# Recommendation model: embedding lookups, pairwise dot products and a three-layer MLP

A Trainium2 kernel in raw Bass, and a series of changes to it. Each change is traced through the code, then its result is given.

The batch of 2048 is handled as 16 tiles of 128 samples, and each `step` overlaps the lookup of one tile, the pair products of the tile before it and the MLP of the tile before that. The gpsimd engine gathers embedding rows by indirect DMA, while five tables of 1000 rows are kept on chip as three bf16 parts and looked up by one-hot matmuls. The tensor engine turns seven groups of features into `xt`, forms pair products in four units in `pgram`, and runs the MLP through `pmix` and `ph1`. The vector and scalar engines share the PSUM copies, the splitting of tables through `stage`, `rest` and `parts`, and the activations. Semaphores carry every order between engines, with most counts derived from the tile, group, unit or table number.

## The inputs

The reference program's inputs, by name, type and shape:

~~~text
r_dense_features: float32 [2048, 128]
ids: int32 [2048, 26]
tbl_0: float32 [1250, 128]
tbl_1: float32 [1250, 128]
tbl_2: float32 [125000, 128]
tbl_3: float32 [1000, 128]
tbl_4: float32 [1000, 128]
tbl_5: float32 [1000, 128]
tbl_6: float32 [12500, 128]
tbl_7: float32 [1250, 128]
tbl_8: float32 [1000, 128]
tbl_9: float32 [1250, 128]
tbl_10: float32 [1000, 128]
tbl_11: float32 [1000, 128]
tbl_12: float32 [1250, 128]
tbl_13: float32 [12500, 128]
tbl_14: float32 [1250, 128]
tbl_15: float32 [12500, 128]
tbl_16: float32 [1000, 128]
tbl_17: float32 [1250, 128]
tbl_18: float32 [1000, 128]
tbl_19: float32 [1250, 128]
tbl_20: float32 [12500, 128]
tbl_21: float32 [1000, 128]
tbl_22: float32 [1000, 128]
tbl_23: float32 [12500, 128]
tbl_24: float32 [1250, 128]
tbl_25: float32 [12500, 128]
W_top1: float32 [607, 512]
b_top1: float32 [512]
W_top2: float32 [512, 256]
b_top2: float32 [256]
W_top3: float32 [256, 1]
~~~

## The kernel

This version passes the check below.

~~~python
from contextlib import ExitStack
import numpy as np
import concourse.bass as bass
from concourse import mybir
F32 = mybir.dt.float32
F16 = mybir.dt.float16
BF16 = mybir.dt.bfloat16
I32 = mybir.dt.int32
ALU = mybir.AluOpType
ACT = mybir.ActivationFunctionType
B, D, NF = 2048, 128, 27
NE = NF - 1
P = 128
TILES = B // P
SLOTS = 32
NJ = NF - 1
Q, G = 4, P // 4
N1, N2 = 512, 256
PER_GROUP = 4
GROUPS = [range(a, min(a + PER_GROUP, NF)) for a in range(0, NF, PER_GROUP)]
NG = len(GROUPS)
VOCAB = [1250, 1250, 125000, 1000, 1000, 1000, 12500, 1250, 1000, 1250, 1000, 1000, 1250, 12500, 1250,
         12500, 1000, 1250, 1000, 1250, 12500, 1000, 1000, 12500, 1250, 12500]
VS = 1000
VC = 8
VP = VS // VC
IN_GROUP = [0, 1, 1, 1, 1, 1, 0]
LOOKUPS = sum(IN_GROUP)
HOT_GROUP = [g for g, n in enumerate(IN_GROUP) for _ in range(n)]
AHEAD = 3
RING = 2 * LOOKUPS
assert 2 * LOOKUPS % RING == 0
def place_features():
    looked = [f for f, v in enumerate(VOCAB) if v == VS][:LOOKUPS]
    rest = [-1] + [f for f in range(NE) if f not in looked]
    slots, order = [], iter(looked)
    for group, n in zip(GROUPS, IN_GROUP):
        for c in range(len(group)):
            slots.append((next(order) if c >= len(group) - n else rest.pop(0)) + 1)
    return slots, looked
SLOT_FEATURE, LOOKED = place_features()
FETCHED = [f for f in SLOT_FEATURE if f == 0 or f - 1 not in LOOKED]
GRAM_AT = [1, 2, 4, 5]
UNITS = 4
UG = G // UNITS
BG = UG // 2
RECTS = []
_at = 0
for _s in range(0, NJ, 3):
    _c = min(3, NJ - _s)
    RECTS.append((_s, _c, min(_s + 3, NJ), _at))
    _at += _c * RECTS[-1][2]
PAIRS = _at
KP = -(-PAIRS // P)
K1, K2 = KP + 1, N1 // P
M1, M2 = N1 // P, N2 // P
LOADS = 7
def pair_rows():
    rows = np.full(KP * P, -1, np.int64)
    for s, c, r, off in RECTS:
        for a in range(c):
            for i in range(r):
                j = s + a + 1
                if i < j:
                    x, y = sorted((SLOT_FEATURE[i], SLOT_FEATURE[j]))
                    rows[off + a * r + i] = D + x * NF - x * (x + 1) // 2 + y - x - 1
    return rows
def build(nc, dense, ids, ids_t, tables, w1p, w1a, w1b, b1, w2, b2, w3, out):
    with ExitStack() as ctx:
        def sb(name, shape, dt=F32):
            return ctx.enter_context(nc.sbuf_tensor(name, shape, dt))
        def sem(name):
            return ctx.enter_context(nc.semaphore(name))
        ident = sb("ident", [P, P])
        ids_sb = sb("ids_sb", [P, 2, NE], I32)
        emb = sb("emb", [P, 2, len(FETCHED), D])
        ids_all = sb("ids_all", [P, 2, LOOKUPS, P], I32)
        ids_16 = sb("ids_16", [P, 2, LOOKUPS, P], F16)
        row_of = sb("row_of", [P, VC, P], F16)
        stage = sb("stage", [P, 2, VC, D])
        rest = sb("rest", [P, 2, VC, D])
        parts = sb("parts", [P, LOOKUPS, 3, VC, D], BF16)
        onehot = sb("onehot", [P, RING, VC, P], BF16)
        xt = sb("xt", [P, 2, G, Q, SLOTS])
        dense_t = sb("dense_t", [P, 2, P])
        blocks = sb("blocks", [P, 2, G, NJ])
        turned = sb("turned", [P, NJ, SLOTS])
        pairs = sb("pairs", [P, 2, KP * P])
        pairs_t = sb("pairs_t", [P, KP, P])
        h1 = sb("h1", [P, M1, P])
        h2 = sb("h2", [P, M2, P])
        y_sb = sb("y_sb", [1, 2, P])
        w1_sb = sb("w1_sb", [P, K1, N1])
        w1b_sb = sb("w1b_sb", [P, N1])
        w2_sb = sb("w2_sb", [P, K2, N2])
        w3_sb = sb("w3_sb", [P, M2])
        b1_sb = sb("b1_sb", [P, M1])
        b2_sb = sb("b2_sb", [P, M2])
        pt = [ctx.enter_context(nc.psum_tensor(f"pt{k}", [P, PER_GROUP, P], F32)) for k in range(2)]
        pgram = ctx.enter_context(nc.psum_tensor("pgram", [P, 4, 512], F32))
        pmix = ctx.enter_context(nc.psum_tensor("pmix", [P, 512], F32))
        ph1 = ctx.enter_context(nc.psum_tensor("ph1", [P, M1, P], F32))
        ppairs = pmix[:, 0:KP * P].rearrange("p (k s) -> p k s", k=KP)
        ph2 = pmix[:, 0:N2].rearrange("p (m s) -> p m s", m=M2)
        py = pmix[0:1, KP * P:KP * P + P]
        s_zero = sem("s_zero")
        s_ident = sem("s_ident")
        s_weights = sem("s_weights")
        s_pads = sem("s_pads")
        s_w1 = sem("s_w1")
        s_ids = [sem(f"s_ids{k}") for k in range(2)]
        s_dense = [sem(f"s_dense{k}") for k in range(2)]
        s_ids_all = [sem(f"s_ids_all{k}") for k in range(2)]
        s_stage = [sem(f"s_stage{k}") for k in range(2)]
        s_row_of = sem("s_row_of")
        s_16 = sem("s_16")
        s_part = [sem(f"s_part{k}") for k in range(3)]
        s_rest = sem("s_rest")
        s_hot = sem("s_hot")
        s_rows = [[sem(f"s_rows{k}_{g}") for g in range(NG)] for k in range(2)]
        s_go = sem("s_go")
        s_turned = sem("s_turned")
        s_xt = sem("s_xt")
        s_dt = sem("s_dt")
        s_gram = sem("s_gram")
        s_blk = [sem("s_blk_dve"), sem("s_blk_act")]
        s_flip = sem("s_flip")
        s_pick = [sem("s_pick_dve"), sem("s_pick_act")]
        s_pp = sem("s_pp")
        s_pe = sem("s_pe")
        s_l1 = sem("s_l1")
        s_r1 = sem("s_r1")
        s_l2 = sem("s_l2")
        s_r2 = sem("s_r2")
        s_l3 = sem("s_l3")
        s_y = sem("s_y")
        s_out = [sem("s_out0"), sem("s_out1")]
        block = ctx.enter_context(nc.Block())
        def fetched(group):
            return [SLOT_FEATURE[slot] for slot in group if SLOT_FEATURE[slot] in FETCHED]
        def steps(eng, step):
            step(0, 0, True, False, False)
            step(0, 1, True, True, False)
            step(1, 0, True, True, True)
            step(1, 1, True, True, True)
            with eng.Fori(2, TILES // 2 - 1) as i:
                step(i, 0, True, True, True)
                step(i, 1, True, True, True)
            step(TILES // 2 - 1, 0, True, True, True)
            step(TILES // 2 - 1, 1, True, True, True)
            step(TILES // 2, 0, False, True, True)
            step(TILES // 2, 1, False, False, True)
        def following(i, k):
            if isinstance(i, int) and 2 * i + k == TILES - 1:
                return None
            return i + (k + 1) // 2, (k + 1) % 2
        def back(i, k, n):
            return i + (k - n) // 2, (k - n) % 2
        def wait(eng, s, value):
            if not isinstance(value, int) or value > 0:
                eng.wait_ge(s, value)
        @block.sync
        def _(sp):
            def load(i, k):
                if not isinstance(i, int) or i > 0:
                    sp.wait_ge(s_turned, NG * (2 * i + k - 1))
                sp.dma_start(ids_sb[:, k, :], ids[bass.ts(2 * i + k, P), :]).then_inc(s_ids[k], 16)
                sp.dma_start(emb[:, k, 0, :], dense[bass.ts(2 * i + k, P), :]).then_inc(s_dense[k], 16)
                sp.dma_start(ids_all[:, k, :, :], ids_t[:, bass.ts(2 * i + k, P)].partition_broadcast(P)
                             ).then_inc(s_ids_all[k], 16)
            def load_table(n):
                if n >= 2:
                    sp.wait_ge(s_part[2], n - 1)
                sp.dma_start(stage[0:VP, n % 2, :, :],
                             tables[LOOKED[n]].rearrange("(p c) d -> p c d", c=VC)).then_inc(s_stage[n % 2], 16)
            def store(i, k):
                sp.wait_ge(s_y, 2 * i + k + 1)
                sp.dma_start(out[bass.ts(2 * i + k, P), :].rearrange("s o -> o s"),
                             y_sb[:, k, :]).then_inc(s_out[k], 16)
            load(0, 0)
            for n in range(2):
                load_table(n)
            load(0, 1)
            for n in range(2, LOOKUPS):
                load_table(n)
            loads = [(w1_sb[:, 0:KP, :], w1p.rearrange("(c p) n -> p c n", p=P)),
                     (w1_sb[:, KP, :], w1a), (w1b_sb[:], w1b),
                     (w2_sb[:], w2.rearrange("(c p) n -> p c n", p=P)),
                     (w3_sb[:], w3), (b1_sb[:], b1), (b2_sb[:], b2)]
            assert len(loads) == LOADS
            for dst, src in loads:
                sp.dma_start(dst, src).then_inc(s_weights, 16)
            load(1, 0)
            load(1, 1)
            store(0, 0)
            with sp.Fori(2, TILES // 2) as i:
                load(i, 0)
                store(i - 2, 1)
                load(i, 1)
                store(i - 1, 0)
            store(TILES // 2 - 2, 1)
            store(TILES // 2 - 1, 0)
            store(TILES // 2 - 1, 1)
            for s in s_out:
                sp.wait_ge(s, 16 * (TILES // 2))
        @block.gpsimd
        def _(pool):
            pool.memset(ident[:], 0.0).then_inc(s_zero, 1)
            pool.wait_ge(s_zero, 1)
            pool.affine_select(out=ident[:], in_=ident[:], compare_op=ALU.not_equal, fill=1.0, base=0,
                               pattern=[[-1, P]], channel_multiplier=1).then_inc(s_ident, 1)
            pool.iota(row_of[:], pattern=[[1, VC], [0, P]], base=0, channel_multiplier=VC,
                      allow_small_or_imprecise_dtypes=True).then_inc(s_row_of, 1)
            def gather(i, k):
                pool.wait_ge(s_ids[k], 16 * (i + 1))
                pool.sem_inc(s_go, 1)
                for g, group in enumerate(GROUPS):
                    if not isinstance(i, int) or i > 0:
                        pool.wait_ge(s_turned, NG * (2 * i + k - 2) + g + 1)
                        pool.sem_inc(s_go, 1)
                    for f in fetched(group):
                        if f:
                            pool.indirect_dma_start(
                                out=emb[:, k, FETCHED.index(f), :], out_offset=None, in_=tables[f - 1],
                                in_offset=bass.IndirectOffsetOnAxis(ap=ids_sb[:, k, f - 1:f], axis=0),
                            ).then_inc(s_rows[k][g], 16)
            gather(0, 0)
            gather(0, 1)
            with pool.Fori(1, TILES // 2) as i:
                gather(i, 0)
                gather(i, 1)
        @block.tensor
        def _(pe):
            def turn(i, k, g):
                n = NG * k + g
                rows = fetched(GROUPS[g])
                pe.wait_ge(s_rows[k][g], 16 * sum(f > 0 for f in rows) * (i + 1))
                if g == 0:
                    pe.wait_ge(s_dense[k], 16 * (i + 1))
                wait(pe, s_xt, NG * 2 * i + n - 1)
                for c, f in enumerate(rows):
                    last = pe.transpose(pt[n % 2][:, c, :], emb[:, k, FETCHED.index(f), :], ident[:])
                for c in range(IN_GROUP[g]):
                    table = sum(IN_GROUP[:g]) + c
                    n_hot = LOOKUPS * k + table
                    pe.wait_ge(s_hot, 2 * LOOKUPS * i + n_hot + 1)
                    if isinstance(i, int) and (i, k) == (0, 0):
                        pe.wait_ge(s_part[2], table + 1)
                    for part in range(3):
                        for v in range(VC):
                            last = pe.matmul(pt[n % 2][:, len(rows) + c, :], parts[0:VP, table, part, v, :],
                                             onehot[0:VP, n_hot % RING, v, :],
                                             start=(part == 0 and v == 0), stop=(part == 2 and v == VC - 1))
                last.then_inc(s_turned, 1)
            def gram(i, k, u):
                if u == 0:
                    pe.wait_ge(s_xt, NG * (2 * i + k + 1))
                for s in s_blk:
                    wait(pe, s, UNITS * (2 * i + k) + u - 1)
                for c in range(UG):
                    bank = 2 * (u % 2) + c // BG
                    at = (c % BG) * Q * NJ
                    four = xt[:, k, u * UG + c, :, :]
                    last = pe.matmul(pgram[:, bank, at:at + Q * NJ], four.rearrange("p q f -> p (q f)"),
                                     four[:, :, 1:NF], start=True, stop=True)
                last.then_inc(s_gram, 1)
            def turn_pairs(i, k):
                for s in s_pick:
                    pe.wait_ge(s, 2 * i + k + 1)
                wait(pe, s_y, 2 * i + k)
                for c in range(KP):
                    last = pe.transpose(ppairs[:, c, :], pairs[:, k, bass.ts(c, P)], ident[:])
                last.then_inc(s_pp, 1)
            def layer1(i, k):
                pe.wait_ge(s_pe, 2 * i + k + 1)
                pe.wait_ge(s_dt, 2 * i + k + 1)
                if isinstance(i, int) and (i, k) == (0, 0):
                    pe.wait_ge(s_weights, 16 * LOADS)
                    pe.wait_ge(s_w1, 1)
                for m in range(M1):
                    for c in range(K1):
                        rhs = pairs_t[:, c, :] if c < KP else dense_t[:, k, :]
                        last = pe.matmul(ph1[:, m, :], w1_sb[:, c, bass.ts(m, P)], rhs,
                                         start=(c == 0), stop=(c == K1 - 1))
                last.then_inc(s_l1, 1)
            def layer2(i, k):
                pe.wait_ge(s_r1, 2 * i + k + 1)
                for m in range(M2):
                    for c in range(K2):
                        last = pe.matmul(ph2[:, m, :], w2_sb[:, c, bass.ts(m, P)], h1[:, c, :],
                                         start=(c == 0), stop=(c == K2 - 1))
                last.then_inc(s_l2, 1)
            def layer3(i, k):
                pe.wait_ge(s_r2, 2 * i + k + 1)
                for c in range(M2):
                    last = pe.matmul(py, w3_sb[:, c:c + 1], h2[:, c, :], start=(c == 0), stop=(c == M2 - 1))
                last.then_inc(s_l3, 1)
            def step(i, k, tile, gram_, mlp):
                for g in range(NG):
                    if tile:
                        turn(i, k, g)
                    if mlp and g == 1:
                        turn_pairs(*back(i, k, 2))
                    if gram_ and g in GRAM_AT:
                        gram(*back(i, k, 1), GRAM_AT.index(g))
                    if mlp and g == 3:
                        layer1(*back(i, k, 2))
                    if mlp and g == 5:
                        layer2(*back(i, k, 2))
                    if mlp and g == 6:
                        layer3(*back(i, k, 2))
            pe.wait_ge(s_ident, 1)
            pe.wait_ge(s_pads, 3)
            steps(pe, step)
        def copy_blocks(eng, copy, i, k, u, half):
            eng.wait_ge(s_gram, UNITS * (2 * i + k) + u + 1)
            if u == 0:
                wait(eng, s_flip, 2 * i + k - 1)
            for q in (2 * half, 2 * half + 1):
                rows = slice(SLOTS * q, SLOTS * q + SLOTS)
                src = pgram[rows, 2 * (u % 2):2 * (u % 2) + 2, 0:BG * Q * NJ]
                src = src.rearrange("p b (c q j) -> p b c q j", c=BG, q=Q)[:, :, :, q, :]
                dst = blocks[rows, k, u * UG:(u + 1) * UG, :].rearrange("p (b c) j -> p b c j", b=2)
                last = copy(dst, src)
            last.then_inc(s_blk[half], 1)
        def pick(eng, copy, i, k, rects, engine):
            eng.wait_ge(s_flip, 2 * i + k + 1)
            wait(eng, s_pp, 2 * i + k - 1)
            for s, c, r, off in rects:
                last = copy(pairs[:, k, off:off + c * r].rearrange("p (c r) -> p c r", c=c),
                            turned[:, s:s + c, 0:r])
            last.then_inc(s_pick[engine], 1)
        @block.vector
        def _(dve):
            def copy(dst, src):
                return dve.tensor_copy(dst, src)
            def split_tables(g):
                for n in [n for n in range(LOOKUPS) if HOT_GROUP[n] == g]:
                    dve.wait_ge(s_part[0], n + 1)
                    dve.tensor_tensor(rest[0:VP, n % 2, :, :], stage[0:VP, n % 2, :, :],
                                      parts[0:VP, n, 0, :, :], ALU.subtract).then_inc(s_rest, 1)
                    dve.wait_ge(s_part[1], n + 1)
                    dve.tensor_tensor(parts[0:VP, n, 2, :, :], rest[0:VP, n % 2, :, :],
                                      parts[0:VP, n, 1, :, :], ALU.subtract).then_inc(s_part[2], 1)
            def make_hot(i, k, g):
                for c in range(IN_GROUP[g]):
                    table = sum(IN_GROUP[:g]) + c
                    used = table - RING
                    pair, parity = back(i, k, -(used // LOOKUPS))
                    if not isinstance(i, int) or 2 * pair + parity >= 0:
                        dve.wait_ge(s_turned, NG * (2 * pair + parity) + HOT_GROUP[used % LOOKUPS] + 1)
                    n_hot = LOOKUPS * k + table
                    dve.tensor_tensor(onehot[0:VP, n_hot % RING, :, :],
                                      ids_16[0:VP, k, table, :].unsqueeze(1).to_broadcast([VP, VC, P]),
                                      row_of[0:VP, :, :],
                                      ALU.is_equal).then_inc(s_hot, 1)
            def flip(i, k):
                for s in s_blk:
                    dve.wait_ge(s, UNITS * (2 * i + k + 1))
                for s in s_pick:
                    wait(dve, s, 2 * i + k)
                dve.transpose(turned[:], blocks[:, k, :, :].rearrange("p g j -> p j g")).then_inc(s_flip, 1)
            def copy_dense(i, k):
                dve.wait_ge(s_xt, NG * (2 * i + k + 1))
                wait(dve, s_l1, 2 * i + k - 1)
                copy(dense_t[:, k, :].rearrange("p (q g) -> p q g", q=Q),
                     xt[:, k, :, :, 0].rearrange("p g q -> p q g")).then_inc(s_dt, 1)
            def relu2(i, k):
                dve.wait_ge(s_l2, 2 * i + k + 1)
                wait(dve, s_l3, 2 * i + k)
                for m in range(M2):
                    last = dve.tensor_scalar(h2[:, m, :], ph2[:, m, :], b2_sb[:, m:m + 1], 0.0, ALU.add, ALU.max)
                last.then_inc(s_r2, 1)
            def put_y(i, k):
                dve.wait_ge(s_l3, 2 * i + k + 1)
                wait(dve, s_out[k], 16 * i)
                copy(y_sb[:, k, :], py).then_inc(s_y, 1)
            def step(i, k, tile, gram, mlp):
                first = isinstance(i, int) and (i, k) == (0, 0)
                if first:
                    dve.wait_ge(s_16, 1)
                    for g in range(AHEAD):
                        split_tables(g)
                        make_hot(i, k, g)
                for g in range(NG):
                    if tile and g + AHEAD < NG:
                        if first:
                            split_tables(g + AHEAD)
                        make_hot(i, k, g + AHEAD)
                    elif tile and following(i, k):
                        if g + AHEAD == NG:
                            dve.wait_ge(s_16, 2 * i + k + 2)
                        make_hot(*following(i, k), g + AHEAD - NG)
                    if gram and g in GRAM_AT:
                        copy_blocks(dve, copy, *back(i, k, 1), GRAM_AT.index(g), 0)
                    if mlp and g == 5:
                        relu2(*back(i, k, 2))
                    if gram and g == 6:
                        if isinstance(i, int) and (i, k) == (0, 1):
                            dve.wait_ge(s_weights, 16 * LOADS)
                            dve.tensor_tensor(w1_sb[:, KP, :], w1_sb[:, KP, :], w1b_sb[:],
                                              ALU.add).then_inc(s_w1, 1)
                        flip(*back(i, k, 1))
                        pick(dve, copy, *back(i, k, 1), RECTS[0::2], 0)
                        copy_dense(*back(i, k, 1))
                    if mlp and g == 6:
                        put_y(*back(i, k, 2))
            dve.memset(xt[:, :, :, :, NF:SLOTS].rearrange("p k g q f -> p (k g q) f"), 0.0).then_inc(s_pads, 1)
            for k in range(2):
                dve.memset(pairs[:, k, PAIRS:KP * P], 0.0).then_inc(s_pads, 1)
            dve.wait_ge(s_row_of, 1)
            steps(dve, step)
        @block.scalar
        def _(act):
            def copy(dst, src):
                return act.activation(dst, src, ACT.Copy)
            def copy_pairs(i, k):
                act.wait_ge(s_pp, 2 * i + k + 1)
                wait(act, s_l1, 2 * i + k)
                copy(pairs_t[:], ppairs).then_inc(s_pe, 1)
            def relu1(i, k):
                act.wait_ge(s_l1, 2 * i + k + 1)
                wait(act, s_l2, 2 * i + k)
                for m in range(M1):
                    last = act.activation(h1[:, m, :], ph1[:, m, :], ACT.Relu, bias=b1_sb[:, m:m + 1])
                last.then_inc(s_r1, 1)
            def round_table(n):
                act.wait_ge(s_stage[n % 2], 16 * (n // 2 + 1))
                copy(parts[0:VP, n, 0, :, :], stage[0:VP, n % 2, :, :]).then_inc(s_part[0], 1)
                act.wait_ge(s_rest, n + 1)
                copy(parts[0:VP, n, 1, :, :], rest[0:VP, n % 2, :, :]).then_inc(s_part[1], 1)
            def shrink_ids(i, k):
                act.wait_ge(s_ids_all[k], 16 * (i + 1))
                wait(act, s_hot, LOOKUPS * (2 * i + k - 1))
                copy(ids_16[:, k, :, :], ids_all[:, k, :, :]).then_inc(s_16, 1)
            def copy_group(i, k, g):
                group = GROUPS[g]
                act.wait_ge(s_turned, NG * (2 * i + k) + g + 1)
                if g == 0 and (not isinstance(i, int) or i > 0):
                    act.wait_ge(s_gram, UNITS * (2 * i + k - 1))
                    act.wait_ge(s_dt, 2 * i + k - 1)
                copy(xt[:, k, :, :, group[0]:group[-1] + 1].rearrange("p g q f -> p q g f"),
                     pt[(NG * k + g) % 2][:, 0:len(group), :].rearrange("p f (q g) -> p q g f", q=Q)
                     ).then_inc(s_xt, 1)
            def step(i, k, tile, gram, mlp):
                if isinstance(i, int) and (i, k) == (0, 0):
                    shrink_ids(0, 0)
                for g in range(NG):
                    if tile and g == 2 and following(i, k):
                        shrink_ids(*following(i, k))
                    if isinstance(i, int) and (i, k) == (0, 0):
                        for table in range(LOOKUPS):
                            if HOT_GROUP[table] == g + AHEAD or g == 0 and HOT_GROUP[table] < AHEAD:
                                round_table(table)
                    if tile:
                        copy_group(i, k, g)
                    if mlp and g == 1:
                        copy_pairs(*back(i, k, 2))
                    if gram and g in GRAM_AT:
                        copy_blocks(act, copy, *back(i, k, 1), GRAM_AT.index(g), 1)
                    if mlp and g == 3:
                        relu1(*back(i, k, 2))
                    if gram and g == 6:
                        pick(act, copy, *back(i, k, 1), RECTS[1::2], 1)
            steps(act, step)
def kernel(**inputs):
    import concourse.bacc as bacc
    from concourse.bass_utils import run_bass_kernel_spmd
    w1 = np.asarray(inputs["W_top1"])
    rows = pair_rows()
    w1p = np.zeros((KP * P, N1), w1.dtype)
    w1p[rows >= 0] = w1[rows[rows >= 0]]
    arrays = {
        "dense": inputs["r_dense_features"], "ids": inputs["ids"],
        "ids_t": np.asarray(inputs["ids"])[:, LOOKED].T,
        **{f"tbl_{f}": inputs[f"tbl_{f}"] for f in range(NE)},
        "w1p": w1p, "w1a": w1[0:D], "w1b": w1[w1.shape[0] - D:],
        "b1": np.asarray(inputs["b_top1"]).reshape(M1, P).T,
        "w2": inputs["W_top2"], "b2": np.asarray(inputs["b_top2"]).reshape(M2, P).T,
        "w3": np.asarray(inputs["W_top3"]).reshape(M2, P).T,
    }
    arrays = {n: np.ascontiguousarray(a) for n, a in arrays.items()}
    nc = bacc.Bacc("TRN2", target_bir_lowering=False, num_devices=1)
    aps = {n: nc.dram_tensor(n, a.shape, mybir.dt.from_np(a.dtype), kind="ExternalInput").ap()
           for n, a in arrays.items()}
    out = nc.dram_tensor("out", (B, 1), F32, kind="ExternalOutput").ap()
    build(nc, aps["dense"], aps["ids"], aps["ids_t"], [aps[f"tbl_{f}"] for f in range(NE)], aps["w1p"], aps["w1a"],
          aps["w1b"], aps["b1"], aps["w2"], aps["b2"], aps["w3"], out)
    return run_bass_kernel_spmd(nc, [arrays], core_ids=[0]).results[0]["out"]
~~~

## The check

Each version is built for the chip and then run in the instruction-level simulator with its race detector on. The run must end, and the outputs must be finite and agree with the reference within bounds. A version can fail by a data race (a PSUM bank conflict among them), a semaphore race, a deadlock, NaN or inf, wrong values, a read of memory that it has not written, or a refusal by the build. The simulator fills memory that was never written with NaN and refuses most reads of bytes that still belong to an earlier tile.

## Change 1, to the kernel above

~~~diff
--- before.py
+++ after.py
@@ -336,9 +336,12 @@
                 return dve.tensor_copy(dst, src)
             def split_tables(g):
                 for n in [n for n in range(LOOKUPS) if HOT_GROUP[n] == g]:
-                    dve.wait_ge(s_part[0], n + 1)
-                    dve.tensor_tensor(rest[0:VP, n % 2, :, :], stage[0:VP, n % 2, :, :],
-                                      parts[0:VP, n, 0, :, :], ALU.subtract).then_inc(s_rest, 1)
+                    for m in ([0] if n == 0 else []) + ([n + 1] if n + 1 < LOOKUPS else []):
+                        dve.wait_ge(s_part[0], m + 1)
+                        if m >= 2:
+                            dve.wait_ge(s_part[2], m - 1)
+                        dve.tensor_tensor(rest[0:VP, m % 2, :, :], stage[0:VP, m % 2, :, :],
+                                          parts[0:VP, m, 0, :, :], ALU.subtract).then_inc(s_rest, 1)
                     dve.wait_ge(s_part[1], n + 1)
                     dve.tensor_tensor(parts[0:VP, n, 2, :, :], rest[0:VP, n % 2, :, :],
                                       parts[0:VP, n, 1, :, :], ALU.subtract).then_inc(s_part[2], 1)
~~~

The vector engine's `split_tables` now forms `rest` for table `n + 1` ahead of the last part of table `n`, with table 0 formed first. Two things are to be checked: whether each `s_part[0]` wait in `split_tables` can be met by `round_table` in its printed order, and whether a half of `rest` is overwritten only after both of its readers have finished.

`LOOKUPS` is 5, so `rest` is formed for m = 0 and 1 (both with n = 0), then 2, 3 and 4. `round_table(m)` raises `s_part[0]` to m + 1 once `round_table(m - 1)` has passed `act.wait_ge(s_rest, n + 1)` and `s_part[1]`'s copy; `rest` m - 1 was formed earlier. Refilling `stage` for m = 2, 3, 4 needs `s_part[2]` at 1, 2, 3, which the last parts of tables 0, 1, 2 give before those subtracts. Tables 3 and 4 are rounded at scalar groups 1 and 2, behind `copy_group` of groups 0 and 1. Those need `turn` of group 0, which uses no one-hot, and of group 1, which uses table 0, already split. Every `s_part[0]` wait is met.

Half m % 2 of `rest` last held table m - 2. Its readers are the scalar copy that raises `s_part[1]` and the vector subtract that raises `s_part[2]`, which itself waits for that copy. `dve.wait_ge(s_part[2], m - 1)` guards m = 2, 3, 4; m = 0 and 1 are first uses. Both readers have finished.

Verdict: it passes the check.

Result: the version passed the check.

## Change 2, to the kernel above

~~~diff
--- before.py
+++ after.py
@@ -170,7 +170,7 @@
                              ).then_inc(s_ids_all[k], 16)
             def load_table(n):
                 if n >= 2:
-                    sp.wait_ge(s_part[2], n - 1)
+                    sp.wait_ge(s_rest, n - 1)
                 sp.dma_start(stage[0:VP, n % 2, :, :],
                              tables[LOOKED[n]].rearrange("(p c) d -> p c d", c=VC)).then_inc(s_stage[n % 2], 16)
             def store(i, k):
~~~

`load_table` now waits on `s_rest` instead of `s_part[2]`, at the same count, before it refills a half of `stage`. Two things are to be checked: whether `s_rest` at `n - 1` implies that the scalar engine's copy in `round_table` has finished reading that half, and whether it implies that the vector engine's subtract into `rest` has too.

Half n % 2 of `stage` holds table n - 2 until `load_table(n)` refills it. `s_rest` rises once per table, in the order 0 to 4, so count n - 1 means that the subtract of table n - 2 is complete. That subtract stands behind `dve.wait_ge(s_part[0], n + 1)`, which for table n - 2 is count n - 1. The scalar copy from `stage` in `round_table` raises `s_part[0]` when it completes, so its read ended before the subtract began.

On the vector engine `stage` is an input of one instruction, the subtract into `rest`, and `.then_inc(s_rest, 1)` sits on that instruction. The subtract that raises `s_part[2]` reads `rest` and `parts`. The count therefore covers the vector reader directly.

The loads of tables 2, 3 and 4 wait for 1, 2 and 3. Each count needs no table later than the one two earlier, so the waits run backwards to loads 0 and 1, which carry none. Each half's `s_stage` also reaches its earlier 16 or 32 before the next load is issued.

Verdict: it passes the check.

Result: the version passed the check.

## Change 3, on top of change 1

~~~diff
--- before.py
+++ after.py
@@ -301,12 +301,12 @@
                         turn(i, k, g)
                     if mlp and g == 1:
                         turn_pairs(*back(i, k, 2))
-                    if gram_ and g in GRAM_AT:
-                        gram(*back(i, k, 1), GRAM_AT.index(g))
                     if mlp and g == 3:
                         layer1(*back(i, k, 2))
                     if mlp and g == 5:
                         layer2(*back(i, k, 2))
+                    if gram_ and g in GRAM_AT:
+                        gram(*back(i, k, 1), GRAM_AT.index(g))
                     if mlp and g == 6:
                         layer3(*back(i, k, 2))
             pe.wait_ge(s_ident, 1)
@@ -394,10 +394,10 @@
                         if g + AHEAD == NG:
                             dve.wait_ge(s_16, 2 * i + k + 2)
                         make_hot(*following(i, k), g + AHEAD - NG)
+                    if mlp and g == 5:
+                        relu2(*back(i, k, 2))
                     if gram and g in GRAM_AT:
                         copy_blocks(dve, copy, *back(i, k, 1), GRAM_AT.index(g), 0)
-                    if mlp and g == 5:
-                        relu2(*back(i, k, 2))
                     if gram and g == 6:
                         if isinstance(i, int) and (i, k) == (0, 1):
                             dve.wait_ge(s_weights, 16 * LOADS)
@@ -430,6 +430,7 @@
             def round_table(n):
                 act.wait_ge(s_stage[n % 2], 16 * (n // 2 + 1))
                 copy(parts[0:VP, n, 0, :, :], stage[0:VP, n % 2, :, :]).then_inc(s_part[0], 1)
+            def round_rest(n):
                 act.wait_ge(s_rest, n + 1)
                 copy(parts[0:VP, n, 1, :, :], rest[0:VP, n % 2, :, :]).then_inc(s_part[1], 1)
             def shrink_ids(i, k):
@@ -454,7 +455,11 @@
                     if isinstance(i, int) and (i, k) == (0, 0):
                         for table in range(LOOKUPS):
                             if HOT_GROUP[table] == g + AHEAD or g == 0 and HOT_GROUP[table] < AHEAD:
-                                round_table(table)
+                                if table == 0:
+                                    round_table(0)
+                                if table + 1 < LOOKUPS:
+                                    round_table(table + 1)
+                                round_rest(table)
                     if tile:
                         copy_group(i, k, g)
                     if mlp and g == 1:
~~~

`gram` now follows `layer2`, `relu2` precedes `copy_blocks`, and the scalar engine rounds table `n + 1` before the new `round_rest(n)`. Two things are to be checked: whether the waits on `s_stage`, `s_part` and `s_rest` can all be met in the new rounding order, and whether the tensor, vector and scalar orders at group 5 leave no circular wait among `s_l2`, `s_gram` and `s_blk`.

The scalar order is part 0 of tables 0 and 1, then `round_rest(n)` followed by part 0 of table n + 2, for n = 0 to 2, and `round_rest(3)`, `round_rest(4)`. The vector order is `rest` 0, then for each n `rest` n + 1 and the last part of n. Part 0 of table n + 2 needs its refill, hence `s_part[2]` at n + 1. That last part needs `s_part[0]` at n + 2 for `rest` n + 1 and `s_part[1]` at n + 1, and the scalar engine has already raised both. `round_rest(n)` needs `rest` n, which takes part 0 of table n, also earlier. Part 0 of table 4 also stands behind `copy_group` of group 0, and `round_rest(4)` behind `copy_group` of groups 0 and 1, whose `turn` calls need no table beyond table 0, already split. Every wait points backwards.

At group 5 `layer2` waits for `s_r1`, raised by `relu1` from scalar group 3, and its `s_l2` releases `relu2`. The other count in `relu2`, on `s_l3`, belongs to the preceding step's `layer3`. `gram` of unit 3 waits for `s_blk` at two units of its tile, which both engines copied at groups 1 and 2. It thus runs without `relu2` and raises `s_gram` for both `copy_blocks`. The three semaphores form no circle.

Verdict: it passes the check.

Result: the version passed the check.

## Change 4, on top of change 3

~~~diff
--- before.py
+++ after.py
@@ -170,7 +170,7 @@
                              ).then_inc(s_ids_all[k], 16)
             def load_table(n):
                 if n >= 2:
-                    sp.wait_ge(s_part[2], n - 1)
+                    sp.wait_ge(s_rest, n - 1)
                 sp.dma_start(stage[0:VP, n % 2, :, :],
                              tables[LOOKED[n]].rearrange("(p c) d -> p c d", c=VC)).then_inc(s_stage[n % 2], 16)
             def store(i, k):
@@ -301,6 +301,8 @@
                         turn(i, k, g)
                     if mlp and g == 1:
                         turn_pairs(*back(i, k, 2))
+                    if gram_ and g in GRAM_AT:
+                        gram(*back(i, k, 1), GRAM_AT.index(g))
                     if mlp and g == 3:
                         layer1(*back(i, k, 2))
                     if mlp and g == 5:
~~~

`load_table` now waits on `s_rest` instead of `s_part[2]`, and the tensor engine's `step` gains a `gram` call after `turn_pairs`, alongside the one after `layer2`. Two things are to be checked: whether `s_gram` rises once per unit and `pgram` is rewritten only after `copy_blocks` has read it, and whether `s_rest` at `n - 1` covers every reader of that half of `stage`.

`gram` ends in `last.then_inc(s_gram, 1)`, and `step` now calls it twice at each group in `GRAM_AT`. Step (0, 1) is the first with grams: group 1 issues unit 0 twice, fills banks 0 and 1 of `pgram` twice, and takes `s_gram` to 2. `copy_blocks` for unit 1 waits for 0 + 1 + 1 = 2, so unit 0's second call opens it. It reads banks 2 and 3, first filled by unit 1's `gram` at group 2, behind `turn(0, 1, 2)` with its row waits, three transposes and 24 one-hot matmuls. The vector engine has one `make_hot` between its two copies, so it reads bytes never written.

Unit 0's second call is a further fault: its `s_blk` count is -1, so `wait` skips it, and it rewrites banks that `s_gram` at 1 opened to readers. Those bytes already hold the same products, so the first undefined read is unit 1's.

`s_rest` at n - 1 marks the subtract of table n - 2 complete, and that subtract waited for the scalar copy through `s_part[0]`. Both readers of the `stage` half are covered.

Verdict: it reads memory that it has not written, or goes out of bounds.

Result: the version read memory that it had not written, or went out of bounds.

~~~text
RuntimeError: Attempt to read data for psum tensor pgram (id: 3) accessed memory that's uninitialized
~~~

## Change 5, on top of change 3

~~~diff
--- before.py
+++ after.py
@@ -170,7 +170,7 @@
                              ).then_inc(s_ids_all[k], 16)
             def load_table(n):
                 if n >= 2:
-                    sp.wait_ge(s_part[2], n - 1)
+                    sp.wait_ge(s_rest, n - 1)
                 sp.dma_start(stage[0:VP, n % 2, :, :],
                              tables[LOOKED[n]].rearrange("(p c) d -> p c d", c=VC)).then_inc(s_stage[n % 2], 16)
             def store(i, k):
@@ -299,7 +299,7 @@
                 for g in range(NG):
                     if tile:
                         turn(i, k, g)
-                    if mlp and g == 1:
+                    if mlp and g == 2:
                         turn_pairs(*back(i, k, 2))
                     if mlp and g == 3:
                         layer1(*back(i, k, 2))
@@ -462,7 +462,7 @@
                                 round_rest(table)
                     if tile:
                         copy_group(i, k, g)
-                    if mlp and g == 1:
+                    if mlp and g == 2:
                         copy_pairs(*back(i, k, 2))
                     if gram and g in GRAM_AT:
                         copy_blocks(act, copy, *back(i, k, 1), GRAM_AT.index(g), 1)
~~~

`load_table` now waits on `s_rest` instead of `s_part[2]`, and `turn_pairs` and `copy_pairs` move from group 1 to group 2. Two things are to be checked: whether `s_rest` at `n - 1` covers both readers of the `stage` half being refilled, and whether the waits on `s_pp`, `s_pe` and `s_gram` can be met in the new order while `pmix` and `pairs_t` stay protected.

`s_rest` counts subtracts in table order, so n - 1 marks the subtract of table n - 2, the last occupant of half n % 2 of `stage`. That subtract first waits for `s_part[0]` at n - 1, raised when the scalar copy of the same table has read `stage`. Both readers are finished when `load_table(n)` is issued.

In step t, `turn_pairs` of tile t - 2 waits for `s_pick` at t - 1 and `s_y` at t - 2, both raised by group 6 of step t - 1. It follows `turn` of group 2, whose `s_xt` count needs `copy_group` of group 0. `copy_pairs` then waits for `s_pp`, and for `s_l1` at t - 2, so tile t - 3's `layer1` has read `pairs_t`. `gram` of unit 1 has no wait on `s_pe`; it follows `turn_pairs` and releases `copy_blocks`. `layer1` at group 3 finds `s_pe` coming from scalar group 2.

In `pmix`, `s_y` says that `put_y` has read `py`, after `relu2` read `ph2`. `layer2` overwrites the `ppairs` columns only after `s_r1`, which follows `s_l1` and thus `s_pe`. No wait closes a circle and both buffers stay protected.

Verdict: it passes the check.

Result: the version passed the check.
